# A change to a kernel

A Trainium2 kernel in raw Bass. Each change is traced through the code before it is run; then its result is given, and at the end why.

## The inputs

The reference program's inputs, by name, type and shape:

~~~text
x: float32 [128, 128, 128]
adj: float32 [128, 128, 128]
nodemask: float32 [128, 128]
L0_gnn_W1: float32 [5, 128, 256]
L0_gnn_b1: float32 [5, 256]
L0_gnn_W2: float32 [5, 256, 128]
L0_gnn_b2: float32 [5, 128]
L0_gnn_fusion_w: float32 [5]
L1_gnn_Wq: float32 [128, 128]
L1_gnn_Wk: float32 [128, 128]
L1_gnn_Wv: float32 [128, 128]
L1_gnn_Wo: float32 [128, 128]
L1_gnn_bo: float32 [128]
L2_gnn_W: float32 [128, 128]
L2_gnn_b: float32 [128]
L3_gnn_weight: float32 [5, 128, 128]
L3_gnn_w_ih: float32 [384, 128]
L3_gnn_w_hh: float32 [384, 128]
L3_gnn_b_ih: float32 [384]
L3_gnn_b_hh: float32 [384]
~~~

## The kernel

This version passes the check below. Parts that the changes do not touch are left out, as marked.

~~~python
from contextlib import ExitStack
import concourse.bass as bass
from concourse import mybir
F32 = mybir.dt.float32
F32R = mybir.dt.float32r
ALU = mybir.AluOpType
ACT = mybir.ActivationFunctionType
AX_X = mybir.AxisListType.X
P = 128
GB = 4
NG = 2
W = GB * P
HEADS, DH = 8, 16
NN, NS = 25, 32
GROUPS = [list(range(25)), [0, 1, 2, 3, 4, 5, 6, 7, 8], [0, 9, 10, 11, 12, 13, 14],
          [6, 7, 8, 12, 13, 14], [3, 4, 5, 9, 10, 11]]
NK = len(GROUPS)
PAIR = GB * NG
SLOT = [sum(len(nodes) for nodes in GROUPS[1:c]) for c in range(NK + 1)]
NM = SLOT[NK]
NC = NN + NM
RUNS = [[(0, 1, NN, NN, 0)], [(0, 1, 9, 9, 0)], [(0, 1, 1, 1, 9), (9, 1, 6, 6, 10)], [(6, 2, 6, 3, 16)], [(3, 2, 6, 3, 22)]]
LAYERS = 5
LN_EPS, ADJ_EPS = 1e-5, 1e-6
SCALE = float(DH) ** -0.5
BANKS = 4
PAIRS = GB // 2
PER = dict(
    l0_prep=11, l0_pow=1, sel_mm=1, nat2=1, y_mm=1, y_t=1, w1_mm=2, hid_t=2, z_mm=1, z_t=1, zt_mm=1, z_s=1,
    o_mm=1, o_relu=1, fused=2, fused_mm=NG, y1=NG,
    ln1=3 * NG, ln1_pow=NG, ln2=3 * NG, ln2_pow=NG, ln3=3 * NG, ln3_pow=NG, x1=NG, x2=NG,
    adjt_mm=NG, adj_t=NG, adj_te=NG, x1t_mm=NG, x1_t=NG, x1_b=NG, k_mm=NG, q_mm=NG, v_mm=NG, k_t=2 * NG, q_t=NG, v_p=NG,
    s_mm=PAIRS * NG, s_neg=BANKS * PAIRS * NG, e_act=BANKS * PAIRS * NG, et_mm=BANKS * PAIRS * NG, p_t=BANKS * PAIRS * NG,
    av_mm=PAIRS * NG, o_t=PAIRS * NG, u_mm=PAIRS * NG, den=PAIRS * NG, o_n=PAIRS * NG, ont_mm=NG, on_t=NG,
    wo_mm=NG, y2=NG,
    deg=3 * NG, deg_pow=NG, dinv=NG, x2t_mm=NG, x2_t=NG, t_mm=NG, t_b=NG, t_d=NG, a_mm=NG, a_relu=NG, y3=NG,
)
PER_GRU = dict(
    a_bin=1, nm3=1, x3=1, x3t_mm=1, h_first=1, h_mm=LAYERS - 1, h_tok=LAYERS - 1,
    agg_mm=LAYERS, agg_t=LAYERS, r_mm=LAYERS, hn_mm=LAYERS, in_mm=LAYERS, zg_mm=LAYERS,
    r_act=LAYERS, u_act=LAYERS, n_act=LAYERS, z_act=LAYERS, rv=LAYERS, rw=LAYERS, h_hi=LAYERS, h_lo=LAYERS, agg_hi=LAYERS, hd=LAYERS, he=LAYERS, h_new=LAYERS,
    f_mm=1, y4=1, ln4=3, ln4_pow=1, nm4=1, x4=1,
)
LAG = 3
MERGE = dict(
    tensor=("RBAARRBARRRBARAARBRARARRAAAARABAAARRRRBABRRBRRRARARBRARRRAABAAAAARRRRRBRRRARAABRRARRAABARRRA",
            "ARRABRRARRARRRRRBAAARAAARAAARRRRABARRBRAARRBBARARBARRARARRAAABARARRRRRRABARARBAARRARARABRR"),
    vector=("RRARBBBAARRARAARRABAARAARRRARAAAARARBBRRRRBRRRAAARAARARRBRBARRBRABRAAARARRRARABRRRRRAAARRRBA",
            "ARBARRARARRRAARRARBARAAARRAARABARRRAARRBRABRRRAABRARBARARAAAARRAARRBRRRRBRARRRARBRRAARRABA"),
    scalar=("RAARABARRRBBRRARARAARABARRARBAARAARRBBRBAAARRRRRRRARAAARRRARRRRRAAABBAARARBRRBAAAARRRRARBRRA",
            "RRAARRAARRBRARRAAARAARRRABRRAARAARBARRRAARBBRBRARRAABRRARRABRRRRAAAARRRABRAARARRABARABARRR"),
    gpsimd=("RARRARARRRRAAABBABAARBRAARRARAARRRRABRRRRRRAARRRARBRAABRAARARBAAARRBRRARRRRRRARARRABAAABBBAA",
            "AABRARRRRRRRAARRRAABRRRRRRBRABBARBAAARARAARRAAARRBRRRAARAARRRRRRBRAAAAAABAAARAAARRRRBRARBR"),
)
def attention_steps(half):
    at = (1, half)
    out = [(*at, "te", 0), (*at, "x1_t", 0), (*at, "qkv", 0)]
    for w in range(PAIRS):
        out += [(*at, "s", w)]
        for kind, j in (("max", 0), ("max", 1), ("t", 0), ("max", 2), ("t", 1), ("p", 0), ("max", 3), ("t", 2), ("p", 1),
                        ("t", 3), ("p", 2), ("p", 3)):
            out += [(*at, kind, BANKS * w + j)]
        out += [(*at, "a", w)]
    return out + [(*at, "u", 0), (*at, "u", 1), (*at, "on", 0), (*at, "wo", 0)]
def first_third_steps(half):
    end, last, pair = (1 - half, 1 - half), (2 - half, 1 - half), (0, 0)
    second = [(*last, "x2_t", 0), (*last, "l2_t", 0), (*last, "l2_agg", 0), (*end, "adj_t", 0), (*end, "l0_add", 0)]
    if half == 0:
        return [(*pair, "l0_deg", 0), (*last, "x2", 0), *second, (*pair, "l0_prep", 0), (*end, "x1", 0),
                (*pair, "l0_nat2", 0), (*pair, "l0_y", 0), (*pair, "l0_hid", 0), (*pair, "l0_hid", 1)]
    return [(*pair, "l0_z", 0), (*pair, "l0_zt", 0), (*pair, "l0_out", 0), (*last, "x2", 0), (*pair, "l0_fuse", 0),
            *second, (*end, "x1", 0)]
def gated_steps(half):
    this, other, new = (2, half), (3 - half, 1 - half), (2 - half, 1 - half)
    slots = [(*this, 0), (*other, 3), (*this, 1), (*other, 4), (*this, 2)]
    out = []
    for n, (lag, g, layer) in enumerate(slots):
        def step(kind):
            return lag, g, kind, layer
        if n == 0:
            out += [step("agg"), step("agg_lo")]
# ... lines 82 to 86 left out
        if n + 1 < len(slots):
            nxt = slots[n + 1]
            out += [(*nxt[:2], "turn", nxt[2]), step("in"), (*nxt[:2], "agg", nxt[2]), (*nxt[:2], "agg_lo", nxt[2]), step("z")]
        else:
            out += [step("in"), (*other, "end", 0), (*new, "bin", 0), (*new, "x3", 0), step("z"),
                    (*new, "begin", 0), (*other, "out", 0), step("h_new")]
    return out
def body_steps(merge):
    out = []
    for half in range(NG):
        threads = dict(A=iter(attention_steps(half)), B=iter(first_third_steps(half)), R=iter(gated_steps(half)))
        out += [(thread, *next(threads[thread])) for thread in merge[half]]
        assert all(next(left, None) is None for left in threads.values())
    return out
BODY = {engine: body_steps(merge) for engine, merge in MERGE.items()}
SLOTS = [(g, k) for thread, _, g, kind, k in BODY["tensor"] if kind == "agg"]
BEFORE = {slot: SLOTS[n - 1] for n, slot in enumerate(SLOTS)}
LAG_OF = {(g, k): lag for thread, lag, g, kind, k in BODY["tensor"] if kind == "agg"}
def gnn_stack_kernel(nc, x, adj, nodemask, W1, b1, W2, b2, fusion_w, Wq, Wk, Wv, Wo, bo, L2W, L2b,
                     Wl, w_ih, w_hh, b_ih, b_hh, out):
    NB = x.shape[0]
    ITERS = NB // (GB * NG)
    with ExitStack() as ctx:
        def sb(name, shape, dt=F32):
            return ctx.enter_context(nc.sbuf_tensor(name, shape, dt))
        def sem(name):
            return ctx.enter_context(nc.semaphore(name))
        S = {name: sem(name) for name in PER}
        SG = {name: [sem(f"{name}_g{g}") for g in range(NG)] for name in PER_GRU}
# ... lines 116 to 118 left out
        x_in = [sem(f"x_in{g}") for g in range(NG)]
        small_in = [sem(f"small_in{g}") for g in range(NG)]
        adj_in = [sem(f"adj_in{g}") for g in range(NG)]
        adjr_in = [sem(f"adjr_in{g}") for g in range(NG)]
        out_done = [sem(f"out_done{g}") for g in range(NG)]
        def wait(eng, name, it, k):
            eng.wait_ge(S[name], it * PER[name] + k)
        def wait_g(eng, name, g, it, k):
            eng.wait_ge(SG[name][g], it * PER_GRU[name] + k)
        def wait_before(eng, name, it, g):
            if it + g > 0:
                wait(eng, name, it + g - 1, PER[name] // NG * (NG - g))
        def program(eng, engine, steps, begun=()):
            for kind in begun:
                assert (0, kind) in [(lag, kind) for _, lag, g, kind, k in BODY[engine]]
            for it in range(ITERS + LAG):
                for thread, lag, g, kind, k in BODY[engine]:
                    if 0 <= it - lag < ITERS and not (it == 0 and kind in begun):
                        steps(it - lag, g, kind, k)
        ident = sb("ident", [P, P])
        ident_small = sb("ident_small", [P, NS])
        member = sb("member", [P, NK, NS])
        member_p = sb("member_p", [P, NK])
        member_x = sb("member_x", [P, NK, NS])
        block_p = sb("block_p", [P, GB])
        head_p = sb("head_p", [P, HEADS])
        slot_p = sb("slot_p", [P, 2])
        sel = sb("sel", [P, GB, NS])
# ... lines 147 to 149 left out
        stage = sb("stage", [P, 18, P])
        wT = sb("wT", [P, 18, P])
        WQ, WK, WV, WO, WL2, WHH, WIH, WL, MASK, BIAS = 0, 1, 2, 3, 4, 5, 8, 11, 16, 17
        comp_hi = sb("comp_hi", [P, LAYERS, 3 * P], F32R)
        comp_lo = sb("comp_lo", [P, LAYERS, 3 * P], F32R)
# ... lines 155 to 157 left out
        W2s = sb("W2s", [P, NK, 2, P])
        b1c = wT[:, BIAS, 0:2 * NK].rearrange("p (g h) -> p g h", h=2)
        b2c = wT[:, BIAS, 2 * NK:3 * NK]
        fw = sb("fw", [P, NK])
        fwx = sb("fwx", [P, NK])
# ... lines 163 to 202 left out
        y2 = [sb(f"y2_{g}", [P, GB, P]) for g in range(NG)]
# ... lines 204 to 206 left out
        xT = [sb("xT", [P, GB, P])] * NG
        x2T = [sb("x2T", [P, GB, P])] * NG
        qT = [sb("qT", [P, GB, P])] * NG
        km = [sb("km", [P, GB, 2, P])] * NG
        vp = [sb("vp", [P, GB, HEADS, NS])] * NG
# ... lines 212 to 214 left out
        o_ts = sb("o_ts", [P, PAIRS, 2, 2, P])
        den = sb("den", [P, PAIRS, 2, HEADS])
        o_ns = sb("o_ns", [P, GB, HEADS, DH])
        on_ts = sb("on_ts", [P, GB, P])
# ... lines 219 to 247 left out
        def bank(name):
            return ctx.enter_context(nc.psum_tensor(name, [P, 512], F32))
        Q = [bank(f"Q{j}") for j in range(BANKS)]
        M2, RT, RA, RB = (bank(n) for n in ("M2", "RT", "RA", "RB"))
        def cols(t):
            return t[:, :, :].rearrange("p b d -> p (b d)")
        def group_cols(t, c):
            if c == 0:
                return t[:, 0:PAIR * NN].rearrange("p (b n) -> p b n", b=PAIR)
            return t[:, PAIR * NN:PAIR * NC].rearrange("p (b n) -> p b n", b=PAIR)[:, :, SLOT[c]:SLOT[c + 1]]
        def group_slots(c):
            return slice(0, NN) if c == 0 else slice(NN + SLOT[c], NN + SLOT[c + 1])
        def per_graph(v):
            return v.unsqueeze(2).broadcast_to([P, GB, P])
# ... lines 262 to 264 left out
        WEIGHT_DMAS = 5 + 1 + 1 + 1 + 1 + 2
        BIAS_DMAS = 4
        FIRST_DMAS = 3
        def load_packed_x(eng, g, it):
            b0 = it * (NG * GB) + g * GB
            for b in range(GB):
                eng.dma_start(xs[g][NS * b:NS * b + NS, :], x[b0 + b, 0:NS, :]).then_inc(small_in[g], 16)
        def load_packed_adj(eng, g, it):
            b0 = it * (NG * GB) + g * GB
            for b in range(GB):
                eng.dma_start(adjc[NS * b:NS * b + NS, g, :], adj[b0 + b, 0:NS, 0:NS]).then_inc(small_in[g], 16)
        block = ctx.enter_context(nc.Block())
        @block.sync
        def _(sp):
# ... lines 279 to 297 left out
            def load_small(g, it):
                if it == 0:
                    return
                wait(sp, "y_mm", it - 1, 1)
                load_packed_adj(sp, g, it)
                load_packed_x(sp, g, it)
            def load(g, it):
                b0 = it * (NG * GB) + g * GB
                if g:
                    wait(sp, "adj_t", it, g)
                    wait(sp, "deg", it, 3 * g)
                elif it > 0:
                    wait(sp, "adj_t", it - 1, NG)
                    wait(sp, "deg", it - 1, 3 * NG)
                sp.dma_start(adjn[g][:, :, :], ar[:, b0:b0 + GB, :]).then_inc(adj_in[g], 16)
                if it > 0:
                    wait(sp, "x1", it - 1, g + 1)
                sp.dma_start(xin[g][:, :, :], xr[:, b0:b0 + GB, :]).then_inc(x_in[g], 16)
            def load_again(g, it):
                b0 = it * (NG * GB) + g * GB
                if it > 0:
                    wait_g(sp, "a_bin", g, it - 1, 1)
                sp.dma_start(adjr[g][:, :, :], ar[:, b0:b0 + GB, :]).then_inc(adjr_in[g], 16)
            def store(g, it):
                b0 = it * (NG * GB) + g * GB
                wait_g(sp, "x4", g, it, 1)
                sp.dma_start(outr[:, b0:b0 + GB, :], x4[g][:, :, :]).then_inc(out_done[g], 16)
            ORDER = [(0, 0, "small"), (0, 1, "small"), (3, 0, "store"), (2, 1, "again"), (0, 0, "load"),
# ... lines 326 to 341 left out
            for g in range(NG):
                sp.wait_ge(out_done[g], 16 * (ITERS + 1))
        @block.gpsimd
        def _(pool):
            n = [0]
            def after(ins):
                n[0] += 1
                ins.then_inc(w_pool, 1)
                pool.wait_ge(w_pool, n[0])
            after(pool.memset(stage[:, BIAS, :], 0.0))
            after(pool.memset(ident[:, :], 0.0))
            after(pool.affine_select(out=ident[:, :], in_=ident[:, :], compare_op=ALU.not_equal, fill=1.0,
                                     base=0, pattern=[[-1, P]], channel_multiplier=1))
            after(pool.memset(member[:, :, :], 0.0))
            for c, nodes in enumerate(GROUPS):
                a = 0
                while a < len(nodes):
# ... lines 359 to 362 left out
                    a = b + 1
            after(pool.memset(sel[:, :, :], 0.0))
            for c in range(1, NK):
                for first, runs, step, m, at in RUNS[c]:
                    after(pool.tensor_copy(
                        sel[:, :, at:at + runs * m].rearrange("p b (r n) -> p b r n", r=runs),
                        ident[:, :].rearrange("p (b n) -> p b n", b=GB)[:, :, first:first + runs * step]
                        .rearrange("p b (r n) -> p b r n", r=runs)[:, :, :, 0:m]))
            pool.memset(half_neg[:, :, :], -0.5).then_inc(consts_ready, 1)
            for t in (z_t, f_t, vp[0]):
                after(pool.memset(t[tuple([slice(None)] * len(t.shape))], 0.0))
            pool.memset(vp[0][:, :, :, DH:DH + 1], 1.0).then_inc(zeros_ready, 1)
            def root(v, r):
                return pool.tensor_tensor(r[:, :], v[:, :], half_neg[:, 0, 0:GB], ALU.pow)
            def steps(it, g, kind, k):
                if kind == "l0_deg":
                    wait(pool, "l0_prep", it, 5)
                    pool.tensor_tensor(cols(pow0), cols(deg0_s), cols(half_neg), ALU.pow).then_inc(S["l0_pow"], 1)
                elif kind == "l0_add":
                    wait(pool, "ln1", it, 3 * g + 3)
                    root(ve[g][0], rs[g][0]).then_inc(S["ln1_pow"], 1)
                elif kind == "adj_t":
                    wait(pool, "deg", it, 3 * g + 3)
                    root(deg_s[g], deg_p[g]).then_inc(S["deg_pow"], 1)
                elif kind == "te":
                    wait(pool, "adj_t", it, g + 1)
                    pool.tensor_scalar(cols(adjTe[g]), cols(adjT[g]), 1.0, ADJ_EPS, ALU.mult, ALU.add).then_inc(S["adj_te"], 1)
                elif kind == "x1_t":
                    wait(pool, "x1", it, g + 1)
                    wait_before(pool, "y2", it, g)
                    pool.tensor_tensor(x1b[g][:, :, :], x1[g][:, :, :], bo_row[:, :].unsqueeze(1).broadcast_to([P, GB, P]), ALU.add)\
                        .then_inc(S["x1_b"], 1)
                elif kind == "wo":
                    wait(pool, "ln2", it, 3 * g + 3)
                    root(ve[g][1], rs[g][1]).then_inc(S["ln2_pow"], 1)
                elif kind == "l2_t":
                    wait(pool, "t_b", it, g + 1)
                    wait(pool, "dinv", it, g + 1)
                    pool.tensor_tensor(t_d[:, :, :], t_b[:, :, :], per_graph(dinv[g][:, :]), ALU.mult).then_inc(S["t_d"], 1)
                elif kind == "l2_agg":
                    wait(pool, "ln3", it, 3 * g + 3)
                    root(ve[g][2], rs[g][2]).then_inc(S["ln3_pow"], 1)
                elif kind == "begin" or (kind == "turn" and k):
                    wait_g(pool, "h_hi", g, it, k + 1)
                    pool.tensor_tensor(h_lo[g][:, :], hT[g][:, :], h_hi[g][:, :], ALU.subtract).then_inc(SG["h_lo"][g], 1)
# ... lines 408 to 410 left out
                elif kind == "end":
                    wait_g(pool, "ln4", g, it, 3)
                    root(ve4[g], rs4[g]).then_inc(SG["ln4_pow"][g], 1)
            program(pool, "gpsimd", steps)
        @block.scalar
        def _(act):
            def normalise(o, y, r, n):
                for b in range(GB):
                    ins = act.activation(o[:, b, :], y[:, b, :], ACT.Identity, bias=n[:, b:b + 1], scale=r[:, b:b + 1])
                return ins
            for g in range(NG):
                load_packed_x(act, g, 0)
            act.wait_ge(w_prep, 2)
            act.activation(fw[:, :], fwx[:, :], ACT.Exp).then_inc(w_exp, 1)
            def steps(it, g, kind, k):
                n = GB * g + k
                if kind == "l0_y":
                    wait(act, "y_mm", it, 1)
                    act.activation(cols(y_t), M2[:, 0:PAIR * NC], ACT.Copy).then_inc(S["y_t"], 1)
                elif kind == "l0_hid":
                    if it == 0:
# ... lines 432 to 436 left out
                elif kind == "l0_z":
                    if it == 0:
                        act.wait_ge(zeros_ready, 1)
                    wait(act, "z_mm", it, 1)
                    act.activation(z_t[:, 0, :, 0:NN], M2[:, 0:PAIR * NN].rearrange("p (b n) -> p b n", b=PAIR), ACT.Copy)
                    act.activation(z_t[:, 1, :, 0:NM], M2[:, PAIR * NN:PAIR * NC].rearrange("p (b n) -> p b n", b=PAIR), ACT.Copy)\
                        .then_inc(S["z_t"], 1)
                elif kind == "l0_zt":
                    wait(act, "zt_mm", it, 1)
                    act.activation(z_s[:, :, :, :].rearrange("p c g d -> p (c g d)"), M2[:, :], ACT.Copy).then_inc(S["z_s"], 1)
                elif kind == "l0_out":
                    if it == 0:
                        act.wait_ge(w_fuse, 1)
                    wait(act, "o_mm", it, 1)
                    for c in range(NK):
                        to = f_t[:, 0:PAIR, 0:NN] if c == 0 else o_r[:, :, SLOT[c]:SLOT[c + 1]]
                        ins = act.activation(to, group_cols(M2, c), ACT.Relu, bias=fusion_b2[:, c:c + 1], scale=fusion[:, c:c + 1])
                    ins.then_inc(S["o_relu"], 1)
                elif kind == "adj_t":
                    wait(act, "adjt_mm", it, g + 1)
                    act.activation(cols(adjT[g]), M2[:, :], ACT.Copy).then_inc(S["adj_t"], 1)
                elif kind == "x1_t":
                    wait(act, "x1t_mm", it, g + 1)
                    act.activation(cols(xT[g]), Q[1][:, :], ACT.Copy).then_inc(S["x1_t"], 1)
                elif kind == "qkv":
                    wait(act, "k_mm", it, g + 1)
                    for i in range(2):
                        act.activation(km[g][:, :, i, :], Q[0][:, :].rearrange("p (b k) -> p b k", b=GB), ACT.Copy,
                                       scale=slot_p[:, i:i + 1]).then_inc(S["k_t"], 1)
                    wait(act, "q_mm", it, g + 1)
                    act.activation(cols(qT[g]), Q[2][:, :], ACT.Copy).then_inc(S["q_t"], 1)
                elif kind == "max":
                    wait(act, "s_neg", it, BANKS * PAIRS * g + k + 1)
                    j = k % BANKS
                    for c in range(4):
                        ins = act.activation(e_s[:, j, c, :], Q[j][:, c * P:(c + 1) * P], ACT.Exp, bias=s_ng[:, j, c:c + 1])
                    ins.then_inc(S["e_act"], 1)
                elif kind == "a":
                    wait(act, "av_mm", it, PAIRS * g + k + 1)
                    act.activation(o_ts[:, k, :, :, :].rearrange("p a h q -> p (a h q)"), Q[0][:, :], ACT.Copy).then_inc(S["o_t"], 1)
                elif kind == "on":
                    wait(act, "ont_mm", it, g + 1)
                    act.activation(cols(on_ts), Q[3][:, :], ACT.Copy).then_inc(S["on_t"], 1)
                elif kind == "x2_t":
                    wait(act, "x2t_mm", it, g + 1)
                    act.activation(cols(x2T[g]), M2[:, :], ACT.Copy).then_inc(S["x2_t"], 1)
                elif kind == "begin":
                    if it + g == 0:
                        act.wait_ge(w_evac, 7)
                    wait_g(act, "x3t_mm", g, it, 1)
                    act.activation(hT[g][:, :], RT[:, :], ACT.Copy).then_inc(SG["h_first"][g], 1)
                    wait_g(act, "h_first", g, it, 1)
                    act.activation(h_hi[g][:, :], hT[g][:, :], ACT.Copy).then_inc(SG["h_hi"][g], 1)
                elif kind == "turn" and k:
                    wait_g(act, "h_mm", g, it, k)
                    act.activation(cols(h_tok[g]), RT[:, :], ACT.Copy).then_inc(SG["h_tok"][g], 1)
                    wait_g(act, "h_new", g, it, k)
                    act.activation(h_hi[g][:, :], hT[g][:, :], ACT.Copy).then_inc(SG["h_hi"][g], 1)
                elif kind == "agg":
                    wait_g(act, "agg_mm", g, it, k + 1)
                    act.activation(agg_hi[g][:, :], RT[:, :], ACT.Copy).then_inc(SG["agg_hi"][g], 1)
                elif kind == "r":
                    wait_g(act, "r_mm", g, it, k + 1)
# ... lines 500 to 526 left out
        def _(dve):
            n = [0]
            def after(ins):
                n[0] += 1
                ins.then_inc(w_prep, 1)
                dve.wait_ge(w_prep, n[0])
            def moments(at, y, st, m, v):
                for b in range(GB):
                    ins = dve.bn_stats(st[:, b, :], y[:, b, :])
                at(ins, 1)
                for b in range(GB):
                    ins = dve.bn_aggr(m[:, b, :], st[:, b, :])
                at(ins, 2)
                at(dve.tensor_scalar(v[:, :], m[:, :, 1], LN_EPS, None, ALU.add), 3)
            def front_norm(it, g, j, y):
                name = f"ln{j}"
                def at(ins, k):
                    ins.then_inc(S[name], 1)
                    if k < 3:
                        wait(dve, name, it, 3 * g + k)
                moments(at, y, stats[j - 1], mv[g][j - 1], ve[g][j - 1])
            def last_norm(it, g):
                def at(ins, k):
                    ins.then_inc(SG["ln4"][g], 1)
                    if k < 3:
                        wait_g(dve, "ln4", g, it, k)
                moments(at, y4[g], stats4[g], mv4[g], ve4[g])
            def shift(o, m, r):
                return dve.scalar_tensor_tensor(o[:, :], m[:, :, 0], -1.0, r[:, :], ALU.mult, ALU.mult)
            def normalise(o, y, m, r):
                for b in range(GB):
                    ins = dve.tensor_scalar(o[:, b, :], y[:, b, :], m[:, b, 0:1], r[:, b:b + 1], ALU.subtract, ALU.mult)
                return ins
            def steps(it, g, kind, k):
# ... lines 561 to 563 left out
                    def then(ins):
                        done[0] += 1
                        ins.then_inc(S["l0_prep"], 1)
                        if done[0] < PER["l0_prep"]:
                            wait(dve, "l0_prep", it, done[0])
# ... lines 569 to 599 left out
                elif kind == "l0_fuse":
                    def add(c, run):
                        first, runs, step, m, at = RUNS[c][run]
                        o = f_t[:, 0:PAIR, first:first + runs * step].rearrange("p b (r n) -> p b r n", r=runs)[:, :, :, 0:m]
                        return dve.tensor_tensor(o, o, o_r[:, :, at:at + runs * m].rearrange("p b (r n) -> p b r n", r=runs), ALU.add)
                    wait(dve, "o_relu", it, 1)
                    add(1, 0)
# ... lines 607 to 624 left out
                    dve.tensor_tensor(deg_s[g][:, :], deg[g][:, :], deg_z[g][:, :], ALU.add).then_inc(S["deg"], 1)
                elif kind == "x1":
                    wait(dve, "ln1_pow", it, g + 1)
                    wait_before(dve, "x1t_mm", it, g)
                    wait_before(dve, "x1_b", it, g)
                    normalise(x1[g], xin[g], mv[g][0], rs[g][0]).then_inc(S["x1"], 1)
                elif kind == "x2":
                    wait(dve, "ln2_pow", it, g + 1)
                    normalise(x2[g], y2[g], mv[g][1], rs[g][1]).then_inc(S["x2"], 1)
                    wait(dve, "deg_pow", it, g + 1)
                    dve.scalar_tensor_tensor(dinv[g][:, :], deg[g][:, :], 0.0, deg_p[g][:, :], ALU.not_equal, ALU.mult)\
                        .then_inc(S["dinv"], 1)
                elif kind == "qkv":
                    wait(dve, "v_mm", it, g + 1)
                    dve.tensor_copy(vp[g][:, :, :, 0:DH], Q[3][:, :].rearrange("p (b h d) -> p b h d", b=GB, h=HEADS))\
                        .then_inc(S["v_p"], 1)
                elif kind == "max":
                    wait(dve, "s_mm", it, PAIRS * g + k // BANKS + 1)
                    j = k % BANKS
                    dve.tensor_reduce(s_ng[:, j, :], Q[j][:, :].rearrange("p (c k) -> p c k", c=4), AX_X, ALU.max, negate=True)\
                        .then_inc(S["s_neg"], 1)
                elif kind == "p":
                    wait(dve, "adj_te", it, g + 1)
                    wait(dve, "et_mm", it, BANKS * PAIRS * g + k + 1)
                    w, j = k // BANKS, k % BANKS
                    dve.tensor_tensor(p_s[:, j, :, :].rearrange("p (b h) q -> p b h q", b=2),
                                      Q[j][:, :].rearrange("p (b h q) -> p b h q", b=2, h=2),
                                      adjTe[g][:, 2 * w:2 * w + 2, :].unsqueeze(2).broadcast_to([P, 2, 2, P]), ALU.mult)\
                        .then_inc(S["p_t"], 1)
                elif kind == "u":
                    wait(dve, "u_mm", it, PAIRS * g + k + 1)
                    o4 = Q[1 + k][:, :].rearrange("p (a h d) -> p a h d", a=2, h=HEADS)
                    dve.reciprocal(den[:, k, :, :], o4[:, :, :, DH]).then_inc(S["den"], 1)
                    wait(dve, "den", it, PAIRS * g + k + 1)
                    dve.tensor_tensor(o_ns[:, 2 * k:2 * k + 2, :, :], o4[:, :, :, 0:DH],
                                      den[:, k, :, :].unsqueeze(3).broadcast_to([P, 2, HEADS, DH]), ALU.mult).then_inc(S["o_n"], 1)
                elif kind == "wo":
                    wait(dve, "x1_b", it, g + 1)
                    wait(dve, "wo_mm", it, g + 1)
                    dve.tensor_tensor(cols(y2[g]), Q[0][:, :], cols(x1b[g]), ALU.add).then_inc(S["y2"], 1)
                    wait(dve, "y2", it, g + 1)
                    front_norm(it, g, 2, y2[g])
                elif kind == "l2_t":
                    wait(dve, "t_mm", it, g + 1)
                    dve.tensor_tensor(t_b[:, :, :], M2[:, :].rearrange("p (b d) -> p b d", b=GB),
                                      l2b_row[:, :].unsqueeze(1).broadcast_to([P, GB, P]), ALU.add).then_inc(S["t_b"], 1)
                elif kind == "l2_agg":
                    wait(dve, "x2", it, g + 1)
                    wait(dve, "a_relu", it, g + 1)
                    dve.tensor_tensor(cols(y3[g]), cols(a_r), cols(x2[g]), ALU.add).then_inc(S["y3"], 1)
                    wait(dve, "y3", it, g + 1)
                    front_norm(it, g, 3, y3[g])
                elif kind == "bin":
                    dve.wait_ge(adjr_in[g], (it + 1) * 16)
                    dve.tensor_scalar(cols(a_bin[g]), cols(adjr[g]), 0.0, None, ALU.not_equal).then_inc(SG["a_bin"][g], 1)
                elif kind == "x3":
                    wait(dve, "ln3_pow", it, g + 1)
# ... lines 682 to 736 left out
            dve.wait_ge(w_mm, 1)
            dve.tensor_copy(wT[:, BIAS, :], RA[:, 0:P]).then_inc(w_evac, 1)
            dve.wait_ge(w_evac, 1)
            after(dve.tensor_tensor(fusion_b2[:, :], fusion[:, :], b2c, ALU.mult))
# ... lines 741 to 745 left out
            for i in range(5):
                dve.wait_ge(w_mm, i + 2)
                m = min(4, 17 - 4 * i)
                dve.tensor_copy(wT[:, 4 * i:4 * i + m, :].rearrange("p a b -> p (a b)"), [*Q, RT][i][:, 0:m * P]).then_inc(w_evac, 1)
            dve.wait_ge(w_evac, 6)
            after(dve.tensor_scalar(wT[:, WHH + 2, :], wT[:, WHH + 2, :], 0.5, None, ALU.mult))
            after(dve.tensor_scalar(wT[:, WQ, :], wT[:, WQ, :], SCALE, None, ALU.mult))
            after(dve.tensor_copy(whh_hi[:, :, :], wT[:, WHH:WHH + 3, :]))
            dve.tensor_tensor(whh_lo[:, :, :], wT[:, WHH:WHH + 3, :], whh_hi[:, :, :], ALU.subtract).then_inc(w_evac, 1)
            for i in range(LAYERS):
                dve.wait_ge(w_mm, 7 + i)
# ... lines 757 to 763 left out
        def _(pe):
            def turn(o, i, rows=P):
                return pe.transpose(o, i, ident[0:rows, 0:rows])
            def turn_weights():
                pe.wait_ge(w_in, 16 * WEIGHT_DMAS)
                for i in range(17):
                    ins = turn([*Q, RT][i // 4][:, (i % 4) * P:(i % 4 + 1) * P], stage[:, i, :])
                    if i % 4 == 3 or i == 16:
                        ins.then_inc(w_mm, 1)
            def multiply_weights():
                pe.wait_ge(w_evac, 6)
                for i in range(LAYERS):
                    pe.matmul([RA, RB, *Q][i][:, 0:3 * P], wT[:, WL + i, :], wT[:, WIH:WIH + 3, :].rearrange("p c f -> p (c f)"),
                              start=True, stop=True).then_inc(w_mm, 1)
            def gate(o, l, c, w, g, last, it=None):
                pairs = []
# ... lines 780 to 791 left out
            def slot_before(name, it, g, k):
                g2, k2 = BEFORE[g, k]
                back = LAG_OF[g2, k2] - LAG_OF[g, k] + (SLOTS.index((g, k)) == 0)
                if 0 <= it - back < ITERS:
                    wait_g(pe, name, g2, it - back, k2 + 1)
            def steps(it, g, kind, k):
                n = GB * g + k
                if kind == "l0_nat2":
                    wait(pe, "l0_prep", it, PER["l0_prep"])
                    if it > 0:
                        wait(pe, "y1", it - 1, NG)
# ... lines 803 to 831 left out
                elif kind == "l0_zt":
                    wait(pe, "z_t", it, 1)
                    for c in range(2):
                        for j in range(NG):
                            ins = turn(M2[:, (c * NG + j) * P:(c * NG + j + 1) * P],
                                       z_t[:, c, j * GB:(j + 1) * GB, :].rearrange("p b n -> p (b n)"))
                    ins.then_inc(S["zt_mm"], 1)
                elif kind == "l0_out":
                    wait(pe, "z_s", it, 1)
                    for j in range(NG):
                        pe.matmul(M2[:, j * GB * NN:(j + 1) * GB * NN], z_s[:, 0, j, :], nat[:, j, :, 0:NN], start=True, stop=True)
                        at = PAIR * NN + j * GB * NM
                        ins = pe.matmul(M2[:, at:at + GB * NM], z_s[:, 1, j, :], nat2[:, j, :, :].rearrange("p b n -> p (b n)"),
                                        start=True, stop=True)
                    ins.then_inc(S["o_mm"], 1)
                elif kind == "adj_t":
                    pe.wait_ge(adj_in[g], (it + 1) * 16)
                    if it == 0:
                        wait(pe, "o_relu", it, 1) if g == 0 else wait(pe, "y1", it, 1)
                    else:
                        wait(pe, "a_relu", it - 1, g + 1)
                    for q in range(GB):
                        ins = turn(M2[:, q * P:(q + 1) * P], adjn[g][:, q, :])
                    ins.then_inc(S["adjt_mm"], 1)
                elif kind == "l0_add":
                    wait(pe, "fused", it, 2)
                    wait(pe, "adj_t", it, g + 1)
                    for q in range(GB):
                        ins = turn(M2[:, q * P:(q + 1) * P], f_t[:, g * GB + q:g * GB + q + 4, :].rearrange("p b n -> p (b n)"))
                    ins.then_inc(S["fused_mm"], 1)
                elif kind == "x1_t":
                    if it + g == 0:
                        pe.wait_ge(w_evac, 8)
                    wait(pe, "x1", it, g + 1)
                    wait_before(pe, "o_n", it, g)
                    for q in range(GB):
                        ins = turn(Q[1][:, q * P:(q + 1) * P], x1[g][:, q, :])
                    ins.then_inc(S["x1t_mm"], 1)
                elif kind == "qkv":
                    wait(pe, "x1_t", it, g + 1)
                    wait_before(pe, "y2", it, g)
                    pe.matmul(Q[0][:, :], wT[:, WK, :], cols(xT[g]), start=True, stop=True).then_inc(S["k_mm"], 1)
                    pe.matmul(Q[2][:, :], wT[:, WQ, :], cols(xT[g]), start=True, stop=True).then_inc(S["q_mm"], 1)
                    wait_before(pe, "on_t", it, g)
                    for q in range(GB):
                        ins = pe.matmul(Q[3][:, q * P:(q + 1) * P], xT[g][:, q, :], wT[:, WV, :], start=True, stop=True)
                    ins.then_inc(S["v_mm"], 1)
                elif kind == "s":
                    if k == 0:
                        wait(pe, "k_t", it, 2 * g + 2)
                        wait(pe, "q_t", it, g + 1)
                        wait(pe, "v_p", it, g + 1)
                    else:
                        wait(pe, "p_t", it, BANKS * (PAIRS * g + k))
                        wait(pe, "o_t", it, PAIRS * g + k)
                    for b in range(2):
                        for j in range(BANKS):
                            r = slice(2 * DH * j, 2 * DH * (j + 1))
                            ins = pe.matmul(Q[j][:, 2 * P * b:2 * P * (b + 1)], qT[g][r, 2 * k + b, :],
                                            km[g][r, 2 * k + b, :, :].rearrange("p h k -> p (h k)"), start=True, stop=True)
                    ins.then_inc(S["s_mm"], 1)
                elif kind == "t":
                    wait(pe, "e_act", it, BANKS * PAIRS * g + k + 1)
                    j = k % BANKS
                    for c in range(4):
                        ins = turn(Q[j][:, c * P:(c + 1) * P], e_s[:, j, c, :])
                    ins.then_inc(S["et_mm"], 1)
                elif kind == "a":
                    wait(pe, "p_t", it, BANKS * (PAIRS * g + k + 1))
                    for b in range(2):
                        for h in range(HEADS):
                            c = b * 2 * P + (h // GB) * P
                            r = NS * (h % GB)
                            ins = pe.matmul(Q[0][r:r + NS, c:c + P], vp[g][:, 2 * k + b, h, :], p_s[:, h // 2, 2 * b + h % 2, :],
                                            start=True, stop=True)
                    ins.then_inc(S["av_mm"], 1)
                elif kind == "u":
                    wait(pe, "o_t", it, PAIRS * g + PAIRS)
                    for j in range(4):
                        ins = turn(Q[1 + k][:, j * P:(j + 1) * P], o_ts[:, k, j // 2, j % 2, :])
                    ins.then_inc(S["u_mm"], 1)
                elif kind == "on":
                    wait(pe, "o_n", it, PAIRS * g + PAIRS)
                    for j in range(GB):
                        ins = turn(Q[3][:, j * P:(j + 1) * P], o_ns[:, j, :, :].rearrange("p h d -> p (h d)"))
                    ins.then_inc(S["ont_mm"], 1)
                elif kind == "wo":
                    wait(pe, "on_t", it, g + 1)
                    for j in range(GB):
                        ins = pe.matmul(Q[0][:, j * P:(j + 1) * P], on_ts[:, j, :], wT[:, WO, :], start=True, stop=True)
                    ins.then_inc(S["wo_mm"], 1)
                elif kind == "x2_t":
                    wait(pe, "x2", it, g + 1)
                    if g == 0 and it + 1 < ITERS:
                        wait(pe, "o_relu", it + 1, 1)
                    for q in range(GB):
                        ins = turn(M2[:, q * P:(q + 1) * P], x2[g][:, q, :])
                    ins.then_inc(S["x2t_mm"], 1)
                elif kind == "l2_t":
                    wait(pe, "x2_t", it, g + 1)
                    for q in range(GB):
                        ins = pe.matmul(M2[:, q * P:(q + 1) * P], x2T[g][:, q, :], wT[:, WL2, :], start=True, stop=True)
                    ins.then_inc(S["t_mm"], 1)
                elif kind == "l2_agg":
                    wait(pe, "t_d", it, g + 1)
                    for q in range(GB):
                        ins = pe.matmul(M2[:, q * P:(q + 1) * P], adjT[g][:, q, :], t_d[:, q, :], start=True, stop=True)
                    ins.then_inc(S["a_mm"], 1)
                elif kind == "begin":
# ... lines 941 to 943 left out
                    for q in range(GB):
                        ins = turn(RT[:, q * P:(q + 1) * P], x3[g][:, q, :])
                    ins.then_inc(SG["x3t_mm"][g], 1)
                elif kind == "turn" and k:
                    wait_g(pe, "h_new", g, it, k)
                    slot_before("agg_t", it, g, k)
# ... lines 950 to 986 left out
            pe.wait_ge(bias_in, 16 * BIAS_DMAS)
            turn(RA[:, 0:P], stage[:, BIAS, :]).then_inc(w_mm, 1)
            steps(0, 0, "l0_nat2", 0)
            steps(0, 0, "l0_y", 0)
            program(pe, "tensor", steps, ("l0_nat2", "l0_y"))
_INS = ['x', 'adj', 'nodemask', 'L0_gnn_W1', 'L0_gnn_b1', 'L0_gnn_W2', 'L0_gnn_b2', 'L0_gnn_fusion_w', 'L1_gnn_Wq',
        'L1_gnn_Wk', 'L1_gnn_Wv', 'L1_gnn_Wo', 'L1_gnn_bo', 'L2_gnn_W', 'L2_gnn_b', 'L3_gnn_weight', 'L3_gnn_w_ih',
        'L3_gnn_w_hh', 'L3_gnn_b_ih', 'L3_gnn_b_hh']
def kernel(**inputs):
# ... lines 996 to 1001 left out
    for name in _INS:
        a = _np.ascontiguousarray(inputs[name])
        arrays[f"in_{name}_dram"] = a
        args.append(nc.dram_tensor(f"in_{name}_dram", a.shape, _mybir.dt.from_np(a.dtype), kind="ExternalInput").ap())
    args.append(nc.dram_tensor("out_0_dram", inputs["x"].shape, _mybir.dt.float32, kind="ExternalOutput").ap())
# ... lines 1007 to 1010 left out
~~~

## The check

Each version is built for the chip and then run in the instruction-level simulator with its race detector on. The run must end, and the outputs must be finite and agree with the reference within bounds. A version can fail by a data race, a semaphore race, a deadlock, NaN or inf, wrong values, a read of memory that it has not written, or a refusal by the build. The simulator fills memory that was never written with NaN and refuses most reads of bytes that still belong to an earlier tile. The race detector takes semaphore waits and drains, with what follows from them, as order. Queue order serves between TensorE's matmuls and transposes, except in the row-tile case below; on another engine it does not order a compute instruction's write after an earlier compute instruction's read, whatever the distance. It also counts as data races, when nothing orders them, two engines on one PSUM bank and 32-partition quadrant, reads included; two matmuls from different row tiles of one tiling mode into one bank and quadrant; and two Pool instructions in which different Q7 cores both read or both write the same 16 partitions, the cores being counted from each operand's start partition. A wait on an engine's compute instruction covers its earlier compute instructions. Most reads of SBUF or PSUM bytes last written under another tensor's name are refused, padding included.

## Change 1, to the kernel above

~~~diff
--- before.py
+++ after.py
@@ -43,25 +43,26 @@
 )
 LAG = 3
 MERGE = dict(
-    tensor=("RBAARRBARRRBARAARBRARARRAAAARABAAARRRRBABRRBRRRARARBRARRRAABAAAAARRRRRBRRRARAABRRARRAABARRRA",
-            "ARRABRRARRARRRRRBAAARAAARAAARRRRABARRBRAARRBBARARBARRARARRAAABARARRRRRRABARARBAARRARARABRR"),
-    vector=("RRARBBBAARRARAARRABAARAARRRARAAAARARBBRRRRBRRRAAARAARARRBRBARRBRABRAAARARRRARABRRRRRAAARRRBA",
-            "ARBARRARARRRAARRARBARAAARRAARABARRRAARRBRABRRRAABRARBARARAAAARRAARRBRRRRBRARRRARBRRAARRABA"),
-    scalar=("RAARABARRRBBRRARARAARABARRARBAARAARRBBRBAAARRRRRRRARAAARRRARRRRRAAABBAARARBRRBAAAARRRRARBRRA",
-            "RRAARRAARRBRARRAAARAARRRABRRAARAARBARRRAARBBRBRARRAABRRARRABRRRRAAAARRRABRAARARRABARABARRR"),
-    gpsimd=("RARRARARRRRAAABBABAARBRAARRARAARRRRABRRRRRRAARRRARBRAABRAARARBAAARRBRRARRRRRRARARRABAAABBBAA",
-            "AABRARRRRRRRAARRRAABRRRRRRBRABBARBAAARARAARRAAARRBRRRAARAARRRRRRBRAAAAAABAAARAAARRRRBRARBR"),
+    tensor=("RABRARABRARARBARRABRARABRARARBARARBRARABRARARBARARBRARABRARABRARARBRARARARARARARARRARARARARARAR",
+            "RABRARARABRARARBRARARBARARABRARARBRARARBARARABRARRABRARARBARARARBRARARARARARARARRARARARARARAR"),
+    vector=("RABRARABRARARBARRABRARABRARARBARARBRARABRARARBARARBRARABRARABRARARBRARARARARARARARRARARARARARAR",
+            "RABRARARABRARARBRARARBARARABRARARBRARARBARARABRARRABRARARBARARARBRARARARARARARARRARARARARARAR"),
+    scalar=("RABRARABRARARBARRABRARABRARARBARARBRARABRARARBARARBRARABRARABRARARBRARARARARARARARRARARARARARAR",
+            "RABRARARABRARARBRARARBARARABRARARBRARARBARARABRARRABRARARBARARARBRARARARARARARARRARARARARARAR"),
+    gpsimd=("RABRARABRARARBARRABRARABRARARBARARBRARABRARARBARARBRARABRARABRARARBRARARARARARARARRARARARARARAR",
+            "RABRARARABRARARBRARARBARARABRARARBRARARBARARABRARRABRARARBARARARBRARARARARARARARRARARARARARAR"),
 )
 def attention_steps(half):
-    at = (1, half)
-    out = [(*at, "te", 0), (*at, "x1_t", 0), (*at, "qkv", 0)]
+    at, after = (1, half), (1 - half, 1 - half)
+    out = []
     for w in range(PAIRS):
         out += [(*at, "s", w)]
         for kind, j in (("max", 0), ("max", 1), ("t", 0), ("max", 2), ("t", 1), ("p", 0), ("max", 3), ("t", 2), ("p", 1),
                         ("t", 3), ("p", 2), ("p", 3)):
             out += [(*at, kind, BANKS * w + j)]
         out += [(*at, "a", w)]
-    return out + [(*at, "u", 0), (*at, "u", 1), (*at, "on", 0), (*at, "wo", 0)]
+    return out + [(*after, "te", 0), (*after, "x1_t", 0), (*after, "k", 0), (*at, "u", 0), (*after, "q", 0), (*at, "u", 1),
+                  (*after, "v", 0), (*at, "on", 0), (*at, "wo", 0), (*after, "x1_b", 0)]
 def first_third_steps(half):
     end, last, pair = (1 - half, 1 - half), (2 - half, 1 - half), (0, 0)
     second = [(*last, "x2_t", 0), (*last, "l2_t", 0), (*last, "l2_agg", 0), (*end, "adj_t", 0), (*end, "l0_add", 0)]
@@ -128,6 +129,11 @@
         def wait_before(eng, name, it, g):
             if it + g > 0:
                 wait(eng, name, it + g - 1, PER[name] // NG * (NG - g))
+        def wait_next(eng, name, it, g):
+            if g + 1 < NG:
+                wait(eng, name, it, PER[name] // NG * (g + 2))
+            elif it + 1 < ITERS:
+                wait(eng, name, it + 1, PER[name] // NG)
         def program(eng, engine, steps, begun=()):
             for kind in begun:
                 assert (0, kind) in [(lag, kind) for _, lag, g, kind, k in BODY[engine]]
@@ -386,8 +392,9 @@
                     root(deg_s[g], deg_p[g]).then_inc(S["deg_pow"], 1)
                 elif kind == "te":
                     wait(pool, "adj_t", it, g + 1)
+                    wait_before(pool, "p_t", it, g)
                     pool.tensor_scalar(cols(adjTe[g]), cols(adjT[g]), 1.0, ADJ_EPS, ALU.mult, ALU.add).then_inc(S["adj_te"], 1)
-                elif kind == "x1_t":
+                elif kind == "x1_b":
                     wait(pool, "x1", it, g + 1)
                     wait_before(pool, "y2", it, g)
                     pool.tensor_tensor(x1b[g][:, :, :], x1[g][:, :, :], bo_row[:, :].unsqueeze(1).broadcast_to([P, GB, P]), ALU.add)\
@@ -458,13 +465,14 @@
                 elif kind == "x1_t":
                     wait(act, "x1t_mm", it, g + 1)
                     act.activation(cols(xT[g]), Q[1][:, :], ACT.Copy).then_inc(S["x1_t"], 1)
-                elif kind == "qkv":
+                elif kind == "k":
                     wait(act, "k_mm", it, g + 1)
                     for i in range(2):
-                        act.activation(km[g][:, :, i, :], Q[0][:, :].rearrange("p (b k) -> p b k", b=GB), ACT.Copy,
+                        act.activation(km[g][:, :, i, :], Q[2][:, :].rearrange("p (b k) -> p b k", b=GB), ACT.Copy,
                                        scale=slot_p[:, i:i + 1]).then_inc(S["k_t"], 1)
+                elif kind == "q":
                     wait(act, "q_mm", it, g + 1)
-                    act.activation(cols(qT[g]), Q[2][:, :], ACT.Copy).then_inc(S["q_t"], 1)
+                    act.activation(cols(qT[g]), Q[3][:, :], ACT.Copy).then_inc(S["q_t"], 1)
                 elif kind == "max":
                     wait(act, "s_neg", it, BANKS * PAIRS * g + k + 1)
                     j = k % BANKS
@@ -476,7 +484,7 @@
                     act.activation(o_ts[:, k, :, :, :].rearrange("p a h q -> p (a h q)"), Q[0][:, :], ACT.Copy).then_inc(S["o_t"], 1)
                 elif kind == "on":
                     wait(act, "ont_mm", it, g + 1)
-                    act.activation(cols(on_ts), Q[3][:, :], ACT.Copy).then_inc(S["on_t"], 1)
+                    act.activation(cols(on_ts), Q[1][:, :], ACT.Copy).then_inc(S["on_t"], 1)
                 elif kind == "x2_t":
                     wait(act, "x2t_mm", it, g + 1)
                     act.activation(cols(x2T[g]), M2[:, :], ACT.Copy).then_inc(S["x2_t"], 1)
@@ -634,9 +642,9 @@
                     wait(dve, "deg_pow", it, g + 1)
                     dve.scalar_tensor_tensor(dinv[g][:, :], deg[g][:, :], 0.0, deg_p[g][:, :], ALU.not_equal, ALU.mult)\
                         .then_inc(S["dinv"], 1)
-                elif kind == "qkv":
+                elif kind == "v":
                     wait(dve, "v_mm", it, g + 1)
-                    dve.tensor_copy(vp[g][:, :, :, 0:DH], Q[3][:, :].rearrange("p (b h d) -> p b h d", b=GB, h=HEADS))\
+                    dve.tensor_copy(vp[g][:, :, :, 0:DH], Q[1][:, :].rearrange("p (b h d) -> p b h d", b=GB, h=HEADS))\
                         .then_inc(S["v_p"], 1)
                 elif kind == "max":
                     wait(dve, "s_mm", it, PAIRS * g + k // BANKS + 1)
@@ -653,7 +661,7 @@
                         .then_inc(S["p_t"], 1)
                 elif kind == "u":
                     wait(dve, "u_mm", it, PAIRS * g + k + 1)
-                    o4 = Q[1 + k][:, :].rearrange("p (a h d) -> p a h d", a=2, h=HEADS)
+                    o4 = Q[2 + k][:, :].rearrange("p (a h d) -> p a h d", a=2, h=HEADS)
                     dve.reciprocal(den[:, k, :, :], o4[:, :, :, DH]).then_inc(S["den"], 1)
                     wait(dve, "den", it, PAIRS * g + k + 1)
                     dve.tensor_tensor(o_ns[:, 2 * k:2 * k + 2, :, :], o4[:, :, :, 0:DH],
@@ -863,24 +871,27 @@
                     if it + g == 0:
                         pe.wait_ge(w_evac, 8)
                     wait(pe, "x1", it, g + 1)
-                    wait_before(pe, "o_n", it, g)
+                    wait_before(pe, "p_t", it, g)
                     for q in range(GB):
                         ins = turn(Q[1][:, q * P:(q + 1) * P], x1[g][:, q, :])
                     ins.then_inc(S["x1t_mm"], 1)
-                elif kind == "qkv":
+                elif kind == "k":
                     wait(pe, "x1_t", it, g + 1)
-                    wait_before(pe, "y2", it, g)
-                    pe.matmul(Q[0][:, :], wT[:, WK, :], cols(xT[g]), start=True, stop=True).then_inc(S["k_mm"], 1)
-                    pe.matmul(Q[2][:, :], wT[:, WQ, :], cols(xT[g]), start=True, stop=True).then_inc(S["q_mm"], 1)
-                    wait_before(pe, "on_t", it, g)
+                    pe.matmul(Q[2][:, :], wT[:, WK, :], cols(xT[g]), start=True, stop=True).then_inc(S["k_mm"], 1)
+                elif kind == "q":
+                    wait(pe, "x1_t", it, g + 1)
+                    pe.matmul(Q[3][:, :], wT[:, WQ, :], cols(xT[g]), start=True, stop=True).then_inc(S["q_mm"], 1)
+                elif kind == "v":
+                    wait(pe, "x1_t", it, g + 1)
                     for q in range(GB):
-                        ins = pe.matmul(Q[3][:, q * P:(q + 1) * P], xT[g][:, q, :], wT[:, WV, :], start=True, stop=True)
+                        ins = pe.matmul(Q[1][:, q * P:(q + 1) * P], xT[g][:, q, :], wT[:, WV, :], start=True, stop=True)
                     ins.then_inc(S["v_mm"], 1)
                 elif kind == "s":
                     if k == 0:
                         wait(pe, "k_t", it, 2 * g + 2)
                         wait(pe, "q_t", it, g + 1)
                         wait(pe, "v_p", it, g + 1)
+                        wait_before(pe, "y2", it, g)
                     else:
                         wait(pe, "p_t", it, BANKS * (PAIRS * g + k))
                         wait(pe, "o_t", it, PAIRS * g + k)
@@ -907,13 +918,15 @@
                     ins.then_inc(S["av_mm"], 1)
                 elif kind == "u":
                     wait(pe, "o_t", it, PAIRS * g + PAIRS)
+                    wait_next(pe, "k_t" if k == 0 else "q_t", it, g)
                     for j in range(4):
-                        ins = turn(Q[1 + k][:, j * P:(j + 1) * P], o_ts[:, k, j // 2, j % 2, :])
+                        ins = turn(Q[2 + k][:, j * P:(j + 1) * P], o_ts[:, k, j // 2, j % 2, :])
                     ins.then_inc(S["u_mm"], 1)
                 elif kind == "on":
                     wait(pe, "o_n", it, PAIRS * g + PAIRS)
+                    wait_next(pe, "v_p", it, g)
                     for j in range(GB):
-                        ins = turn(Q[3][:, j * P:(j + 1) * P], o_ns[:, j, :, :].rearrange("p h d -> p (h d)"))
+                        ins = turn(Q[1][:, j * P:(j + 1) * P], o_ns[:, j, :, :].rearrange("p h d -> p (h d)"))
                     ins.then_inc(S["ont_mm"], 1)
                 elif kind == "wo":
                     wait(pe, "on_t", it, g + 1)
~~~

### Trace

1. The diff, hunk by hunk.
- `MERGE`: new strings, one pair used for all four engines.
- `attention_steps`: `te`, `x1_t`, projections (split into `k`, `q`, `v`) and `x1_b` move to `after = (1 - half, 1 - half)`, placed after the second `a` among `u`, `on`, `wo`.
- `wait_next`: new helper.
- Pool: `te` gains a wait on `p_t`; the `x1b` add becomes kind `x1_b`.
- ACT: `k` reads Q[2], `q` reads Q[3], `on` reads Q[1].
- DVE: `v` reads Q[1]; `u` reads Q[2 + k].
- PE: `x1_t` waits `p_t` instead of `o_n`; K goes to Q[2], Q to Q[3], V to Q[1]; `s` at k=0 gains `y2`; `u` goes to Q[2 + k] with `wait_next` on `k_t` or `q_t`; `on` goes to Q[1] with `wait_next` on `v_p`. The waits on `y2` and `on_t` before the projections are gone.

2. Do the strings exhaust the threads? A has 2 × 14 + 10 = 38 steps. B has 13 and 11. In string 0 the 13th B falls after 25 A and 29 R; in string 1 the 11th B falls after 25 A and 29 R. The common tail begins and ends with R and alternates except for one `RR`, so it has two more R than A: 13 A goes with 15 R, giving 38 A and 44 R. The R total depends partly on left-out lines of `gated_steps`; both halves at least agree with each other.

3. Which group does `after` name? Half 0: `at=(1,0)`, `after=(1,1)`. Half 1: `at=(1,1)`, `after=(0,0)`. At body pass 0 only half 1's (0,0) projections run, for it=0. At body pass 1, half 0 attends (it 0, g 0) and projects (0,1); half 1 attends (0,1) and projects (1,0). At pass ITERS, half 1 attends the last group and `after` is skipped. Every group is projected exactly one half before its attention, in order g=0, g=1, as the counters expect.

4. Do the `wait_next` values match? `u` at g=0, k=0: `PER["k_t"]`=4, so 4 // 2 × 2 = 4 in the same it, which is g=1's second increment. At g=1 it waits for (it+1)·4 + 2, g=0 of the next it. `q_t` and `v_p` have PER 2, giving 2 and then (it+1)·2 + 1. On the last group `it + 1 < ITERS` is false and no wait is issued, matching the skipped projection.

5. Can a wait point at a later step? The four engines of `MERGE` share one order. `x1` for the `after` group is B's ninth step in half 0 (after 17 A) and eleventh in half 1 (after 25 A), while `te` is A's 29th. `adj_t` precedes it in B. In A the order is x1_t, k, u0, q, u1, v, on: PE's `u0` needs ACT's `k`, `u1` needs `q`, `on` needs DVE's `v`, all earlier steps. DVE's order is u0, u1, v; PE issues u0, q, u1, v, so neither holds the other. `x1_b` waits `y2` of the current group, produced in `wo` just before. The next half's `wo` waits `x1_b`, already issued. DVE's next `x1` waits `x1t_mm` and `x1_b` of the preceding group, one half earlier. `x3` in R needs `l2_agg`, the fifth or eighth B, well before it. No cycle appears.

6. Bank Q[1]. PE `x1_t` writes it after `wait_before(pe, "p_t", it, g)`: for g=1, it·16 + 8, for g=0 all 16 of it−1. That covers DVE's last read, and ACT's exp read precedes through `e_act` and `et_mm`. Then `v` writes Q[1] after `wait(pe, "x1_t", it, g + 1)`, ACT's read. `on` writes after `v_p`, DVE's read. The next `s` follows `y2`, and y2 ← `wo_mm` ← `on_t`, ACT's read of `on`. Q[1] is ordered throughout.

7. Banks Q[2] and Q[3]. `k` and `q` follow `x1_t` on PE, which waited for all `p_t`. `u0` and `u1` follow `k_t` and `q_t`. With no next group, PE's `a` already waited for `p_t` of all eight. DVE's reads of `u` end at `o_n`, which `on` waits for, so `y2` implies them before `s`. The removed `o_n` and `on_t` waits guarded bank uses that no longer exist there.

8. Bank Q[0]. No projection touches it now. `a` is read by ACT (`o_t`, waited at `u`), then `wo` writes, DVE reads, and `s` waits `y2` of the previous group. For it+g=0 there is no predecessor, only the weight transposes and products; PE's `x1_t` waits `w_evac` 8 and `x1`.

9. Single buffers `xT`, `km`, `qT`, `vp`: is the next group's write ahead of the current group's reads? ACT writes `km` after `k_mm`, and PE issued `k` after the current group's last `s`. `qT` is the same. DVE writes `vp` after `v_mm`, and PE issued `v` after the last `a`. ACT writes `xT` after `x1t_mm`, issued after the previous `v`. The check lets a wait on a compute instruction cover that engine's earlier compute instructions, and the Trainium skill's TensorE page has matmuls start and complete in program order.

10. `den`, `o_ns`, `o_ts`, `on_ts`: DVE's reciprocal over `den` follows `u_mm`, which follows PE's previous `on`, which waited `o_n`. `o_ns` goes by the same chain. `o_ts` is rewritten after `av_mm`, later on PE than the previous `u`; `on_ts` after `ont_mm`, later than the previous `wo`.

11. Pool. `te` may overwrite an `adjTe` shared by both groups; its allocation is left out, but the new `p_t` wait covers either case. `adjT[g]` is rewritten only after `a_relu` of it−1, which follows x2, y2, p_t and so `adj_te`. `x1b` follows `y2` of the group before.

12. First reads happen one body half earlier than they did. `vp` was zeroed by Pool: ACT's `l0_z` waits `zeros_ready`, and z_t → zt_mm → z_s → o_mm → `o_relu` reaches DVE's `l0_fuse`, ahead of `v` on the same engine; the `after` waits completed the memset. `slot_p` and `bo_row` have producers in left-out lines; their readers still come behind `x1` of group 0, hence behind DVE's weight preparation as far as its lines are printed.

13. Do the new kind names `k`, `q`, `v` collide with a gated kind? The hidden lines of `gated_steps` could hold one; the printed gated names are agg, agg_lo, turn, in, z, end, bin, x3, begin, out, h_new and r. No collision shows. Operand legality is unchanged, since only bank indices moved among equal [P, 512] banks.

14. Weighing: no fault follows from the printed lines. The riskiest access is PE's `u0` into Q[2] while ACT may still be copying the next group's keys; `wait_next(pe, "k_t" if k == 0 else "q_t", it, g)` closes it with the right count on first, middle and last passes. What remains is hidden gated kinds and setup. The forecast is that the version passes.

Verdict before the run: it passes the check (chance of passing: 88 in 100).

### Result

The version passed the check.

## Why change 1 passed

A near version deadlocked:

~~~text
DeadlockException: Deadlock detected!
simulate(): machine quiescent with 50 timeline(s) still parked — deadlock:
  core 0 I-107: parked on SemWait { wait: SyncWait { sync_type: semaphore, id: 126, ant_name: Some("adj_t"), wait_mode: sem_ge_imm, wait_value: Some(2), wait_reg: None }, receive_overhead_ns: 0 }
  core 0 I-14341: parked on SemWait { wait: SyncWait { sync_type: semaphore, id: 123, ant_name: Some("x1"), wait_mode: sem_ge_imm, wait_value: Some(1), wait_reg: None }, receive_overhead_ns: 29 }
[cut]
~~~

From that version to this one:

~~~diff
--- before.py
+++ after.py
@@ -44,12 +44,12 @@
 LAG = 3
 MERGE = dict(
-    tensor=("RARBARARARBARARRABRARARARBARARARBRARARARBARARARBRARARABRARARARBRARARABRARARARBARRARABRARARABRAR",
-            "RARABRARARARBARRARARABRARARARBARRARARABRARARARBRARARARBARARARRABRARARARBARARARRABRARARARBARAR"),
-    vector=("RARBARARARBARARRABRARARARBARARARBRARARARBARARARBRARARABRARARARBRARARABRARARARBARRARABRARARABRAR",
-            "RARABRARARARBARRARARABRARARARBARRARARABRARARARBRARARARBARARARRABRARARARBARARARRABRARARARBARAR"),
-    scalar=("RARBARARARBARARRABRARARARBARARARBRARARARBARARARBRARARABRARARARBRARARABRARARARBARRARABRARARABRAR",
-            "RARABRARARARBARRARARABRARARARBARRARARABRARARARBRARARARBARARARRABRARARARBARARARRABRARARARBARAR"),
-    gpsimd=("RARBARARARBARARRABRARARARBARARARBRARARARBARARARBRARARABRARARARBRARARABRARARARBARRARABRARARABRAR",
-            "RARABRARARARBARRARARABRARARARBARRARARABRARARARBRARARARBARARARRABRARARARBARARARRABRARARARBARAR"),
+    tensor=("RABRARABRARARBARRABRARABRARARBARARBRARABRARARBARARBRARABRARABRARARBRARARARARARARARRARARARARARAR",
+            "RABRARARABRARARBRARARBARARABRARARBRARARBARARABRARRABRARARBARARARBRARARARARARARARRARARARARARAR"),
+    vector=("RABRARABRARARBARRABRARABRARARBARARBRARABRARARBARARBRARABRARABRARARBRARARARARARARARRARARARARARAR",
+            "RABRARARABRARARBRARARBARARABRARARBRARARBARARABRARRABRARARBARARARBRARARARARARARARRARARARARARAR"),
+    scalar=("RABRARABRARARBARRABRARABRARARBARARBRARABRARARBARARBRARABRARABRARARBRARARARARARARARRARARARARARAR",
+            "RABRARARABRARARBRARARBARARABRARARBRARARBARARABRARRABRARARBARARARBRARARARARARARARRARARARARARAR"),
+    gpsimd=("RABRARABRARARBARRABRARABRARARBARARBRARABRARARBARARBRARABRARABRARARBRARARARARARARARRARARARARARAR",
+            "RABRARARABRARARBRARARBARARABRARARBRARARBARARABRARRABRARARBARARARBRARARARARARARARRARARARARARAR"),
 )
 def attention_steps(half):
~~~

What decides it is the place of B's `x1` and `l0_add` relative to A's `x1_t` in the second `MERGE` string. The engines issue in program order, and all four use the same string, so a step whose producer needs work that stands behind that step's own wait can never be served.

In half 1, B's tenth step is `l0_add` and its eleventh `x1`; A's 29th is `te` and 30th `x1_t`. In the passing string those B steps come after 22 and 25 A, ahead of the projections.

In the near string they come after 33 and 36 A. PE meets `x1_t` for group (0, 0) first and stops at `wait(pe, "x1", it, g + 1)`, value 1. Its own `l0_add`, which signals `fused_mm` for that group's layer 0 output, stands behind. DVE's `x1` also stands behind `v`, which needs PE's `v_mm`.

The message's `x1` wait with value 1 is likely this PE wait. The `adj_t` wait with value 2 is likely SP's `load` for the next pass, a consequence.

The rule comes from the code's step order; the message supports it. Half 0 was sound in the near version: its `x1` came after 25 A.

On a chip. No chip run of this version is shown, and a pass in the simulator leaves that open.

The trace in hindsight. The forecast was right. Step 5 decided it: `x1` after 17 A in half 0 and after 25 A in half 1, both ahead of A's 29th step. Recounted, those values hold, as do 38 A and 44 R per string, 13 and 11 B, and the wait values 4 and 16. Step 5 did not mention that PE's own `l0_add` must also precede `x1_t`; it does, after 13 and 22 A. Step 2's R total, step 12's `slot_p` and `bo_row`, and step 13's kind names rested partly on left-out lines; the pass settles those doubts for the simulator.

To carry over. When steps move between threads merged by a fixed string, count for each half where the producer step lands before its consumer on every engine, including the consumer's own engine; a producer that needs a step queued behind the consumer's wait deadlocks.
